# A change to a kernel

A Trainium2 kernel in raw Bass. Each change is traced through the code before it is run; then its result is given, and at the end why.

## The inputs

From the reference program:

~~~python
kernel_name = 'mk_seq_preln_d2_jaxref_r8_3889a9'
~~~

The reference program's inputs, by name, type and shape:

~~~text
L0_attn_x: float32 [4, 512, 256]
L0_attn_w_project: float32 [768, 256]
L0_attn_w_out: float32 [256, 256]
L0_ffn_router_w: float32 [2048, 256]
L0_ffn_router_b: float32 [2048]
L0_ffn_expert_w: float32 [8, 256, 256]
L0_ffn_expert_b: float32 [8, 256]
L1_attn_w_qkv: float32 [3072, 256]
L1_attn_w_proj: float32 [256, 2048]
L1_ffn_gate_W_packed: int32 [2048, 128]
L1_ffn_gate_scales: float32 [2048, 8]
L1_ffn_up_W_packed: int32 [2048, 128]
L1_ffn_up_scales: float32 [2048, 8]
L1_ffn_down_W_packed: int32 [256, 1024]
L1_ffn_down_scales: float32 [256, 64]
~~~

## The kernel

This version passes the check below. Parts that the changes do not touch are left out, as marked.

~~~python
from contextlib import ExitStack
from itertools import chain, islice
import numpy as np
import concourse.bass as bass
from concourse import mybir
F32 = mybir.dt.float32
F32R = mybir.dt.float32r
BF16 = mybir.dt.bfloat16
I32 = mybir.dt.int32
ALU = mybir.AluOpType
ACT = mybir.ActivationFunctionType
AX_X = mybir.AxisListType.X
P = 128
B = 4
S = 512
D = 256
KC = D // P
G = S // P
BANK = 512
EPS = 1e-5
class Store:
    def __init__(self, nc, stack):
        self.nc, self.stack = nc, stack
    def sb(self, name, shape, dt, side="left"):
        return self.stack.enter_context(self.nc.sbuf_tensor(name, shape, dt, side=side))
    def sem(self, name):
        return self.stack.enter_context(self.nc.semaphore(name))
def reach(eng, sem, value):
    if not (isinstance(value, int) and value <= 0):
        eng.wait_ge(sem, value)
def wait_alone(eng, sem, value, passed):
    eng.wait_ge(sem, value)
    eng.sem_inc(passed, 1)
# ... lines 34 to 46 left out
E = 8
EO = E * D
# ... lines 49 to 58 left out
class Dequant:
    def __init__(self, st, stage, passed_sp, tag):
        self.passed_sp = passed_sp
        words = stage[:, :, :].rearrange("p a n -> p (a n)").bitcast(I32)
# ... lines 63 to 67 left out
        self.load = [st.sem(f"load_unit{n}_{tag}") for n in (0, 1)]
        self.step = st.sem(f"dequant_{tag}")
    def fetch(self, sp, n, parity, w, s):
        if not isinstance(n, int) or n >= 2:
            wait_alone(sp, self.step, DQ * (n - 1), self.passed_sp)
        sp.dma_start(self.packed[parity], w).then_inc(self.load[parity], 16)
        for k in range(8):
            rows = self.scales[parity][16 * k:16 * (k + 1), :]
            sp.dma_start(rows, s[k:k + 1, :].to_broadcast([16, UC])).then_inc(self.load[parity], 16)
    def pieces(self, dve, n, parity, use, w_lo, w_hi):
        p, mag, code = self.packed[parity], self.mag[:, :, :], self.code
        s = self.scales[parity].rearrange("p (o n) -> p o n", o=1).to_broadcast([P, 2, UC])
        def made(k, ins):
            def piece():
                reach(dve, self.step, DQ * n + k)
                if k == 0:
                    dve.wait_ge(self.load[parity], 16 * 9 * (use + 1))
# ... lines 85 to 87 left out
        return [made(k, ins) for k, ins in enumerate([
# ... lines 89 to 96 left out
            lambda: dve.tensor_tensor(i32, i32, self.sign, ALU.bitwise_xor),
            lambda: dve.tensor_scalar(w_hi, mag, 0.5, None, ALU.mult),
            lambda: dve.scalar_tensor_tensor(w_lo, mag, 0.5, w_hi, ALU.mult, ALU.subtract),
        ])]
H0 = 16
HD0 = D // H0
HG = 4
# ... lines 104 to 110 stand in the diff
    return [
        [(a, 3, k) for k in range(4)],
        [(b, 3, k) for k in range(4)],
        [(a, 2, k) for k in range(3)] + [(a, 0, 0)],
        [(b, 2, k) for k in range(3)] + [(b, 0, 0)],
        [(a, 1, 0), (a, 1, 1), (b, 1, 0), (b, 1, 1)],
# ... lines 117 to 123 stand in the diff
        return work[:1] + [("turn", g)] + work[1:]
    m = max_work(2)
    prepared = m[:2] + PREPARE[:2] + m[2:3] + PREPARE[2:4] + m[3:4] + PREPARE[4:] + m[4:5]
    before = [] if first else [("proj", 0), ("proj", 1)]
    return [
        [("v", 0), ("v", 1), ("turn", 1)] + (m + before if last else prepared + before[:1] + m[5:8] + before[1:] + m[8:]),
        behind_turn(2, max_work(3)),
# ... lines 131 to 133 left out
def in_group(work, den, projects):
    cut = [0] + [round(len(work) * f) for f in (.1, .3, .4, .6, .7, .9, 1)]
    w = [[("work", x) for x in work[a:b]] for a, b in zip(cut, cut[1:])]
    norm = [("norm", q) for q in range(G)] if den else []
# ... lines 138 to 146 left out
def layer0_attention(nc, glob, A):
    X, ps, ident, identb = glob["X"], glob["ps"], glob["ident"], glob["identb"]
    passed_dve, passed_pool, passed_sp = glob["passed"]
    scratch_q, scratch_k = glob["scratch_q"], glob["scratch_k"]
    with ExitStack() as stack:
        st = Store(nc, stack)
        w_f = st.sb("w0_f", [P, KC, 3 * D], F32)
        w_hi = st.sb("w0_hi", [P, KC, 3 * D], BF16)
# ... lines 155 to 160 stand in the diff
        rstd = st.sb("rstd0", [P, G], F32)
        half = st.sb("half0", [P, G], F32)
        xn = st.sb("xn0", [P, G, D], F32)
        xT_hi = st.sb("xT0_hi", [P, KC, S], BF16)
        xT_lo = st.sb("xT0_lo", [P, KC, S], BF16)
        qk_hi = st.sb("qk_hi", [P, 4, S], BF16)
        qk_lo = st.sb("qk_lo", [P, 4, S], BF16)
        qs = st.sb("qs", [SHIFT + 2, H0, S], BF16)
        ks = st.sb("ks", [SHIFT + 2, H0, S], BF16)
        v = st.sb("v0", [P, G, H0, HB], F32)
        bm = st.sb("bm", [P, H0 // 2, 20], F32)
        mx = st.sb("mx", [P, H0, G], F32)
        mt_hi = st.sb("mt_hi", [HG * G, P], BF16)
        mt_lo = st.sb("mt_lo", [HG * G, P], BF16)
        pt = [st.sb(f"pt{k}", [P, HG, S - P * k], F32) for k in range(G)]
        o_raw = st.sb("o_raw", [P, S], F32)
        rec = st.sb("rec0", [P, S], F32)
        oT = st.sb("oT", [P, NG, S], F32)
        EQ = EO // B
        w_next = st.sb("w_next0", [P, 2, KC, EQ], F32)
        b_next = st.sb("b_next", [2, EQ], F32)
        b_part = st.sb("b_part", [2, 3, EQ], BF16)
        quarters = [(w[:, :, :].rearrange("p c (q n) -> p q c n", q=B)) for w in
                    (glob["rw_hi"], glob["rw_lo"], glob["ew_hi"], glob["ew_lo"])]
        b3_q = glob["stage"][:, :, :].rearrange("r m (q n) -> r q m n", q=B)
        load_next, load_b, s_next, s_b3 = st.sem("load_next0"), st.sem("load_b0"), st.sem("next0"), st.sem("b3")
        NEXT = 9
        STACKED = 16 * 8
        rows_set = st.sem("rows_set")
        x_first, x_rest = st.sem("x_first"), st.sem("x_rest")
        load, load_wo = st.sem("load0"), st.sem("load0_wo")
        const, const_v = st.sem("const0"), st.sem("const0v")
# ... lines 193 to 199 stand in the diff
        s_raw, s_den, s_rec, s_oT = st.sem("raw0"), st.sem("den0"), st.sem("rec0s"), st.sem("oT0")
        MAXB, STB, PVB, SELB = (0, 1), (2, 4), 6, 7
        BATCH_WORK = sum(map(len, bank_work(False, False)))
        def bank(n, width=BANK, off=0):
            return ps[:, n * BANK + off:n * BANK + off + width]
        ST_UNITS = [(0, (0, 1)), (0, (2, 3)), (1, (0, 1)), (1, (2, 3)), (2, (0, 1, 2, 3)), (3, (0, 1, 2, 3))]
# ... lines 206 to 209 left out
        def schedule(b, first, last):
            n = len(START) if first else len(START) - 2 + BATCH_WORK * b
            odd = len(START) % 2
            for g, work in enumerate(bank_work(first, last)):
                yield g, in_group(work, not (first and g == 0), g == 0 and not (first or last)), n, odd
                n, odd = n + len(work), (odd + len(work)) % 2
        LAST_WORK = len(START) - 2 + BATCH_WORK * (B - 1) + sum(map(len, bank_work(False, True)))
        assert BATCH_WORK % 2 == 0, "a batch's work starts in the same bank"
        def all_batches(eng, batch):
            batch(0, True, False)
# ... lines 220 to 225 stand in the diff
                for b in range(B):
                    sp.dma_start(X[:, b, :, :], A["x"][b].rearrange("(g p) d -> p g d", p=P)).then_inc(
                        x_rest if b else x_first, 16)
                    if b:
                        continue
                    sp.dma_start(w_f[:, :, :], A["w_project"].rearrange("(c p) n -> p c n", p=P)).then_inc(load, 16)
                sp.wait_ge(const_v, 1)
# ... lines 233 to 257 stand in the diff
                        sp.dma_start(
# ... lines 259 to 267 stand in the diff
                    for n, name in enumerate(("router_w", "expert_w")):
                        sp.dma_start(w_next[:, n, :, :], A[name].rearrange("(c p) (q n) -> q p c n", p=P, q=B)[b]
                                     ).then_inc(load_next, 16)
                    for n, name in enumerate(("router_b", "expert_b")):
                        sp.dma_start(b_next[n:n + 1, :], A[name].rearrange("o (q n) -> q o n", q=B)[b]
                                     ).then_inc(load_b, 16)
                    for g, order, n, odd in schedule(b, first, last):
                        work = [x for kind, x in order if kind == "work"]
                        if not (last and g == NG - 1):
                            g_next = (g + 1) % NG
# ... lines 278 to 284 stand in the diff
                        wait_alone(sp, rows_set, E + 1, passed_sp)
                    for part in range(3):
                        for m in range(2):
                            sp.dma_start(b3_q[part:part + 1, b, m, :], b_part[m:m + 1, part, :]).then_inc(s_b3, 16)
                all_batches(sp, batch)
# ... lines 290 to 302 stand in the diff
                                   in_=sel[:, :].rearrange("p (h r) -> p h r", r=HB),
                                   compare_op=ALU.not_equal, fill=1.0, base=-HD0,
                                   pattern=[[-HB, HG], [0, HB]], channel_multiplier=1).then_inc(const, 1)
                def split_next(b):
                    def after(n, ins):
                        def piece():
# ... lines 309 to 321 left out
                    return [
# ... lines 323 to 325 left out
                        after(1, lambda: pool.tensor_tensor(r_lo, w_next[:, 0, :, :], r_hi.bitcast(F32), ALU.subtract)),
                        after(2, lambda: pool.tensor_tensor(e_lo, w_next[:, 1, :, :], e_hi, ALU.subtract)),
                        after(3, lambda: pool.tensor_tensor(b_next[:, :], b_next[:, :], b_part[:, 0, :], ALU.subtract)),
                        after(6, lambda: pool.tensor_copy(b_part[:, 1, :], b_next[:, :])),
                        after(7, lambda: pool.tensor_tensor(b_next[:, :], b_next[:, :], b_part[:, 1, :], ALU.subtract)),
                        after(8, lambda: pool.tensor_copy(b_part[:, 2, :], b_next[:, :])),
                    ]
                def root(b):
                    wait_alone(pool, s_mv, G * b + G, passed_pool)
                    pool.tensor_scalar(rstd[:, :], mv[:, :, 1], EPS, None, ALU.add).then_inc(s_rstd, 1)
                    wait_alone(pool, s_rstd, 2 * b + 1, passed_pool)
# ... lines 337 to 347 stand in the diff
                        root(b + 1)
                    for g in range(NG):
                        for u, (kt, heads) in enumerate(ST_UNITS):
                            wait_alone(pool, s_exp, 6 * (NG * b + g) + u + 1, passed_pool)
                            t = pt[kt][:, heads[0]:heads[-1] + 1, 0:P]
                            pool.affine_select(out=t, in_=t, compare_op=ALU.is_ge, fill=0.0, base=0,
                                               pattern=[[0, len(heads)], [1, P]],
                                               channel_multiplier=-1).then_inc(s_msk, 1)
                            if g and u % 2:
                                more()
# ... lines 358 to 368 stand in the diff
                        for a, b_ in ((0, 0), (0, 1), (1, 0)):
                            mm = pe.matmul(out, lhs[a](c), rhs[b_](c), start=(n == 0), stop=(n == 3 * KC - 1))
                            n += 1
                    return mm
                def x_transposed(b, c, out):
                    pe.wait_ge(s_xn, G * b + G)
                    for g in range(G):
                        mm = pe.transpose(out(P, P * g), xn[:, g, P * c:P * (c + 1)], ident[:, :])
                    return mm
                def queries_keys(b, m, out):
                    pe.wait_ge(s_xhi, 2 * b + 2)
                    pe.wait_ge(s_xlo, 2 * b + 2)
                    return three(out(), [lambda c: w_hi[:, c, P * m:P * (m + 1)], lambda c: w_lo[:, c, P * m:P * (m + 1)]],
                                 [lambda c: xT_hi[:, c, :], lambda c: xT_lo[:, c, :]])
                def value_rows(half_, out):
                    for t in (2 * half_, 2 * half_ + 1):
                        mm = three(out(D, D * (t % 2)),
                                   [lambda c: xT_hi[:, c, P * t:P * (t + 1)], lambda c: xT_lo[:, c, P * t:P * (t + 1)]],
                                   [lambda c: w_hi[:, c, 2 * D:], lambda c: w_lo[:, c, 2 * D:]])
                    return mm
                def max_scores(b, g, i, o):
                    if i == 0:
                        pe.wait_ge(s_stk[g], STACKED * (b + 1))
                    blocks = max_units(2 * g + i // 5)[i % 5]
                    i = 0
                    while i < 4:
# ... lines 395 to 398 left out
                        pe.matmul(ps[:, o + P * i:o + P * (i + w)], qs[0:SHIFT, h, P * j:P * (j + 1)],
                                  ks[0:SHIFT, h, P * k0:P * (k0 + w)], start=(i == 0), stop=False, skip_group_check=True)
# ... lines 401 to 404 left out
                def projection(b, half_, out):
                    pe.wait_ge(s_oT, NG * b + NG)
                    for t in (2 * half_, 2 * half_ + 1):
                        for g in range(NG):
                            mm = pe.matmul(out(D, D * (t % 2)), oT[:, g, P * t:P * (t + 1)], wo[:, g, :],
                                           start=(g == 0), stop=(g == NG - 1))
                    return mm
                def turn_max(t, g, out):
                    pe.wait_ge(s_mx, t + 1)
                    return pe.transpose(out(P)[0:HG * G, :],
                                        mx[:, HG * g:HG * (g + 1), :].rearrange("p h j -> p (h j)"), ident[:, :])
                def work(b, n, parity, kind, arg, ahead, t_next=0):
                    reach(pe, s_taken, n - 1)
                    def out(width=BANK, off=0):
                        return bank(MAXB[parity], width, off)
                    mm = {
                        "xT": lambda: x_transposed(ahead, arg, out),
                        "qk": lambda: queries_keys(ahead, arg, out),
                        "v": lambda: value_rows(arg, out),
                        "max": lambda: max_scores(b if arg[0] >= 2 else ahead, arg[0], arg[1], MAXB[parity] * BANK),
                        "turn": lambda: turn_max(t_next, arg, out),
                        "proj": lambda: projection(b - 1, arg, out),
                    }[kind]()
                    mm.then_inc(s_work, 1)
                def score_unit(b, g, u):
                    kt, heads = ST_UNITS[u]
                    t = NG * b + g
                    if u == 0:
                        pe.wait_ge(s_shift, 32 * t + 32)
                    reach(pe, s_exp, 6 * t + u - 1)
                    for i, h in enumerate(heads):
                        c, w = st_col(u, i)
                        h += HG * g
                        mm = pe.matmul(ps[:, c:c + w], ks[:, h, P * kt:P * (kt + 1)], qs[:, h, P * kt:],
                                       start=True, stop=True, skip_group_check=True)
                    mm.then_inc(s_st, 1)
                def values(b, g, kt, values_taken):
                    t = NG * b + g
                    pe.wait_ge(s_msk, 6 * t + (2, 4, 5, 6)[kt])
                    if kt == 0:
                        reach(pe, s_raw, t)
                        if g == 0:
                            pe.wait_ge(s_taken, values_taken)
                    for h in range(HG):
                        mm = pe.matmul(ps[HB * h:HB * (h + 1), PVB * BANK + P * kt:(PVB + 1) * BANK],
                                       v[:, kt, HG * g + h, :], pt[kt][:, h, :],
                                       start=(kt == 0), stop=(kt == G - 1), skip_group_check=True)
                    mm.then_inc(s_pv, 1)
                def denominators(t):
                    pe.wait_ge(s_raw, t + 1)
# ... lines 455 to 463 stand in the diff
                        for kind, arg in order:
                            if kind == "score":
                                score_unit(b, g, arg)
                            elif kind == "den":
                                denominators(t - 1)
                            elif kind == "values":
                                values(b, g, arg, first_n + 2)
                            elif kind == "work":
                                work(b, n + i, (odd + i) % 2, *arg, b + 1, t + 1)
                                i += 1
                all_batches(pe, batch)
                denominators(NG * B - 1)
                for t in range(2):
                    work(B, LAST_WORK + t, (LAST_WORK + t) % 2, "proj", t, None)
            @block.scalar
# ... lines 479 to 496 stand in the diff
                    reach(act, s_pv, G * (t - 1) + kt + 1)
                    c, w = st_col(u, 0)
                    per = BANK // w
                    src = ps[:, c:c + len(heads) // per * BANK].rearrange(
                        "p (h q) -> p h q", h=len(heads))[:, :, 0:w]
                    act.activation(pt[kt][:, heads[0]:heads[-1] + 1, :], src, ACT.Exp).then_inc(s_exp, 1)
                def batch(b, first, last):
                    for g, order, n, odd in schedule(b, first, last):
                        i = 0
                        for kind, arg in order:
                            if kind == "score":
                                exponentials(b, g, arg)
                            elif kind == "work":
                                take(b + 1, n + i, (odd + i) % 2, *arg)
                                i += 1
                        t = NG * b + g
                        act.wait_ge(s_pv, G * t + G)
                        reach(act, s_oT, t)
# ... lines 515 to 517 left out
            def _(dve):
                def statistics(b):
                    dve.wait_ge(*((x_first, 16) if isinstance(b, int) and b == 0 else (x_rest, 16 * (B - 1))))
                    for g in range(G):
                        dve.bn_stats(stats[:, g, :], X[:, b, g, :]).then_inc(s_stat, 1)
                    for g in range(G):
                        wait_alone(dve, s_stat, G * b + g + 1, passed_dve)
                        dve.bn_aggr(mv[:, g, :], stats[:, g, :]).then_inc(s_mv, 1)
                dve.memset(wo[:, :, :], 0.0).then_inc(const_v, 1)
                dve.memset(v[:, :, :, :], 0.0).then_inc(const_v, 1)
# ... lines 528 to 536 stand in the diff
                        dve.tensor_scalar(xn[:, g, :], X[:, b, g, :], mv[:, g, 0:1], rstd[:, g:g + 1],
                                          ALU.subtract, ALU.mult).then_inc(s_xn, 1)
                def take(b, n, parity, kind, arg, ahead, t_next=0):
                    src = bank(MAXB[parity])
                    if kind == "xT":
# ... lines 542 to 549 stand in the diff
                        dve.wait_ge(s_work, n + 1)
                        ins = dve.tensor_copy(v[:, 2 * arg:2 * arg + 2, :, 0:HD0],
                                              src.rearrange("p (t h d) -> p t h d", t=2, d=HD0))
                    elif kind == "turn":
                        dve.wait_ge(s_work, n + 1)
                        reach(dve, s_shift, 32 * t_next)
                        dve.tensor_scalar(mt_hi[:, :], src[0:HG * G, 0:P], -1.0, None, ALU.mult).then_inc(s_mthi, 1)
                        dve.wait_ge(s_mthi, t_next + 1)
                        ins = dve.scalar_tensor_tensor(mt_lo[:, :], src[0:HG * G, 0:P], -1.0, mt_hi[:, :], ALU.mult,
                                                       ALU.subtract)
                    elif kind == "proj":
                        dve.wait_ge(s_work, n + 1)
                        xr = X[:, b - 1, 2 * arg:2 * arg + 2, :]
                        ins = dve.tensor_tensor(xr, src.rearrange("p (t n) -> p t n", t=2), xr, ALU.add)
                    else:
                        g, i = arg
# ... lines 566 to 568 left out
                    ins.then_inc(s_taken, 1)
                    if kind == "xT":
                        dve.wait_ge(s_taken, n + 1)
                        dve.sem_inc(s_xlo, 1)
                    if kind == "max" and arg[1] == 9:
                        row_max(arg[0], n)
                def row_max(g, n):
                    pr = slice(2 * g, 2 * g + 2)
                    dve.wait_ge(s_taken, n + 1)
                    m4 = mx[:, HG * g:HG * (g + 1), :].rearrange("p (r h) j -> p r h j", h=2)
# ... lines 579 to 581 left out
                    dve.tensor_reduce(m4[:, :, :, 1], bm[:, pr, 16:20].rearrange("p r (h k) -> p r h k", h=2), AX_X, ALU.max)
                    dve.tensor_copy(m4[:, :, :, 0], bm[:, pr, 8:16].rearrange("p r (h k) -> p r h k", h=2)[:, :, :, 3])\
                       .then_inc(s_mx, 1)
                def normalise(t, g, q):
                    dve.wait_ge(s_den, t + 1)
                    dve.reciprocal(rec[:, P * q:P * (q + 1)], bank(SELB, P, P * q)).then_inc(s_rec, 1)
                    if q == G - 1:
# ... lines 589 to 594 stand in the diff
                    if not last:
                        statistics(b + 1)
                    for g, order, n, odd in schedule(b, first, last):
                        i = 0
                        for kind, arg in order:
                            if kind == "norm":
                                normalise(NG * b + g - 1, (g - 1) % NG, arg)
                            elif kind == "work":
                                take(b, n + i, (odd + i) % 2, *arg, b + 1, NG * b + g + 1)
# ... lines 604 to 607 left out
                for q in range(G):
                    normalise(NG * B - 1, NG - 1, q)
# ... lines 610 to 613 left out
ZERO_STEP = 2.0 ** -100
# ... lines 615 to 621 left out
def layer0_mixture(nc, glob, A):
    X, ps, ident = glob["X"], glob["ps"], glob["ident"]
    passed_dve, passed_pool, _ = glob["passed"]
    with ExitStack() as stack:
        st = Store(nc, stack)
        rw_hi, rw_lo, ew_hi, ew_lo = (glob[n] for n in ("rw_hi", "rw_lo", "ew_hi", "ew_lo"))
        b3 = glob["stage"][0:4, :, :]
        q_next = st.sb("q_next", [P, KC, NW // B], F32)
        p_next = st.sb("p_next", [P, H1 // B, D], F32)
        wq_q = [w[:, :, :].rearrange("p c (q n) -> p q c n", q=B) for w in (glob["wq_hi"], glob["wq_lo"])]
        wp_q = [w[:, :, :].rearrange("p (q h) n -> p q h n", q=B) for w in (glob["wp_hi"], glob["wp_lo"])]
        ones4 = st.sb("ones4", [4, P], BF16)
        ties = st.sb("ties", [P, E, P], BF16)
        mag = st.sb("mag_logits", [P, E, D], BF16)
# ... lines 636 to 639 left out
        xn = st.sb("xn1", [P, 4, D], F32)
        xr_hi = st.sb("xr_hi", [P, KC, S], F32R)
        xr_lo = st.sb("xr_lo", [P, KC, S], F32R)
        xf = st.sb("xf", [P, KC, S], F32)
        xb_hi = [st.sb(f"xb_hi{n}", [P, KC, P], BF16) for n in range(2)]
        xb_lo = [st.sb(f"xb_lo{n}", [P, KC, P], BF16) for n in range(2)]
        lg = [st.sb(f"lg{n}", [P, E, D], F32) for n in range(2)]
        far, wt = st.sb("far", [P, E, D], F32), st.sb("wt", [P, E, D], F32)
        s4, h4 = st.sb("s4", [P, 4, D], F32), st.sb("h4", [P, 4, D], F32)
        h2, a2, c2 = (st.sb(n, [P, 2, D], F32) for n in ("h2", "a2", "c2"))
        m1, n1, c1, m2, both, mid = (st.sb(n, [P, D], F32) for n in ("m1", "n1", "c1", "m2", "both", "mid"))
        cw = [st.sb(f"cw{n}", [P, E], F32) for n in range(2)]
        load_next, s_next, const = st.sem("load_next1"), st.sem("next1"), st.sem("const1")
# ... lines 653 to 664 left out
        def over_experts(a, experts=E):
            return a[:, :].rearrange("p (o n) -> p o n", o=1).to_broadcast([P, experts, D])
        def all_batches(eng, batch):
            batch(0, True, False)
            with eng.Fori(1, B - 1) as b:
# ... lines 670 to 674 left out
        with nc.Block() as block:
            @block.sync
            def _(sp):
                def batch(b, first, last):
                    reach(sp, s_next, NEXT * b)
                    sp.dma_start(q_next[:, :, :], A["w_qkv"].rearrange("(c p) (q n) -> q p c n", p=P, q=B)[b]
                                 ).then_inc(load_next, 16)
                    sp.dma_start(p_next[:, :, :], A["w_proj"].rearrange("(q h p) n -> q p h n", p=P, q=B)[b]
                                 ).then_inc(load_next, 16)
                all_batches(sp, batch)
            @block.gpsimd
            def _(pool):
                pool.memset(half[:, :], -0.5).then_inc(const, 1)
                pool.memset(ones4[:, :], 1.0).then_inc(const, 1)
                for e in range(E):
                    pool.tensor_scalar(ties[:, e, :], glob["identb"][:, :], tie_break(e), None, ALU.mult).then_inc(const, 1)
                def split_next(b, k):
                    wait_alone(pool, s_next_hi, 2 * b + k + 1, passed_pool)
                    w, (hi, lo) = ((q_next, wq_q), (p_next, wp_q))[k]
                    pool.tensor_tensor(lo[:, b], w[:, :, :], hi[:, b], ALU.subtract).then_inc(s_next, 1)
                def tile_low(n, t):
                    wait_alone(pool, s_xbhi, n + 1, passed_pool)
                    pool.tensor_tensor(xb_lo[t % 2][:, :, :], xf[:, :, P * t:P * (t + 1)], xb_hi[t % 2][:, :, :],
                                       ALU.subtract).then_inc(s_xblo, 1)
                def from_middle(n, t):
                    wait_alone(pool, s_top, TOP * n + TOP, passed_pool)
                    if not isinstance(n, int) or n:
                        wait_alone(pool, s_cw, E * n, passed_pool)
                    pool.tensor_tensor(wt[:, :, :], lg[t % 2][:, :, :], over_experts(mid), ALU.subtract).then_inc(s_mid, 1)
# ... lines 704 to 717 left out
            def _(pe):
                pe.wait_ge(const, 2 + E)
                def products(out, x_hi, x_lo, w_hi, w_lo, cols, bias):
                    pe.matmul(out, ones4[:, :], bias, start=True, stop=False)
                    for c in range(KC):
                        pe.matmul(out, x_hi(c), w_hi[:, c, cols], start=False, stop=False)
                        pe.matmul(out, x_hi(c), w_lo[:, c, cols], start=False, stop=False)
                        mm = pe.matmul(out, x_lo(c), w_hi[:, c, cols], start=False, stop=(c == KC - 1))
                    return mm
                def x_transposed(b):
                    pe.wait_ge(s_xn, 4 * b + 4)
                    reach(pe, s_lg, NU * 4 * b)
                    for c in range(KC):
# ... lines 731 to 733 left out
                def router(b, n, t):
# ... lines 735 to 737 left out
                    tok = slice(P * t, P * (t + 1))
                    for u in range(NU):
                        reach(pe, s_lg, NU * (n - 1) + u + 1)
                        cols = slice(BANK * u, BANK * (u + 1))
                        products(bank(u), lambda c: xr_hi[:, c, tok], lambda c: xr_lo[:, c, tok], rw_hi, rw_lo, cols,
                                 b3[:, 0, cols]).then_inc(s_rt, 1)
                    for u in range(NU):
                        pe.wait_ge(s_abs, NU * n + u + 1)
                        for e in (2 * u, 2 * u + 1):
                            mm = pe.matmul(bank(u, D, D * (e % 2)), ties[:, e, :], mag[:, e, :], start=False, stop=True,
                                           skip_group_check=True)
                        mm.then_inc(s_pert, 1)
                def experts(n, t):
                    pe.wait_ge(s_xbhi, n + 1)
                    pe.wait_ge(s_xblo, n + 1)
                    for u in range(NU):
                        reach(pe, s_c, E * (n - 1) + 2 * (u + 1))
                        cols = slice(BANK * u, BANK * (u + 1))
# ... lines 756 to 768 left out
            def _(act):
                def x_parts(b):
                    reach(act, s_xblo, 4 * b)
                    for c in range(KC):
# ... lines 773 to 775 left out
                def tile_high(b, n, t):
                    act.wait_ge(s_xhi, 4 * b + 4)
                    reach(act, s_u, NU * (n - 1))
                    act.activation(xb_hi[t % 2][:, :, :], xf[:, :, P * t:P * (t + 1)], ACT.Copy).then_inc(s_xbhi, 1)
                def logits(n, t):
# ... lines 781 to 784 left out
                    for u in range(NU):
                        act.wait_ge(s_pert, NU * n + u + 1)
                        if u == 0:
                            reach(act, s_mid, n - 1)
                            reach(act, s_far, n - 1)
# ... lines 790 to 813 left out
            def _(dve):
                dve.wait_ge(const, 2)
# ... lines 816 to 821 left out
                def normalised(b):
                    dve.wait_ge(s_rstd, 2 * b + 2)
                    for j in range(4):
                        dve.tensor_scalar(xn[:, j, :], X[:, b, j, :], mv[:, j, 0:1], rstd[:, j:j + 1],
                                          ALU.subtract, ALU.mult).then_inc(s_xn, 1)
                def x_low(b):
                    for c in range(KC):
                        dve.wait_ge(s_xhi, 4 * b + 2 * c + 2)
                        dve.tensor_tensor(xr_lo[:, c, :], xf[:, c, :], xr_hi[:, c, :].bitcast(F32), ALU.subtract).then_inc(s_xlo, 1)
# ... lines 831 to 858 left out
                def from_second(n, t):
                    dve.tensor_tensor(far[:, :, :], lg[t % 2][:, :, :], over_experts(m2), ALU.subtract).then_inc(s_far, 1)
                def token_weights(n, t):
                    dve.wait_ge(s_far, n + 1)
                    dve.wait_ge(s_wt, n + 1)
                    for e in range(E):
                        dve.scalar_tensor_tensor(wt[:, e, :], far[:, e, :], 0.0, wt[:, e, :], ALU.is_ge, ALU.mult,
                                                 accum_out=cw[t % 2][:, e:e + 1]).then_inc(s_cw, 1)
                def weigh(b, n, t):
                    c_t = cw[t % 2]
                    dve.wait_ge(s_cw, E * n + E)
                    x = X[:, b, t, :]
                    for u in range(NU):
                        dve.wait_ge(s_u, NU * n + u + 1)
                        for e in (0, 1):
                            dve.scalar_tensor_tensor(x, bank(4 + u, D, D * e), c_t[:, 2 * u + e:2 * u + e + 1], x,
                                                     ALU.mult, ALU.add).then_inc(s_c, 1)
                            dve.wait_ge(s_c, E * n + 2 * u + e + 1)
# ... lines 877 to 901 left out
def layer1_attention(nc, glob, A):
    X, ps, ident = glob["X"], glob["ps"], glob["ident"]
    passed_dve, passed_pool, passed_sp = glob["passed"]
    with ExitStack() as stack:
        st = Store(nc, stack)
# ... lines 907 to 937 left out
        const, const_v = st.sem("const2"), st.sem("const2v")
        s_stat, s_mv, s_rstd = st.sem("stat2"), st.sem("mv2s"), st.sem("rstd2s")
        s_xn, s_tp, s_xhi, s_xlo = st.sem("xn2s"), st.sem("tp2"), st.sem("xhi2"), st.sem("xlo2")
        s_qk, s_qkhi, s_qklo = st.sem("qk1"), st.sem("qk1hi"), st.sem("qk1lo")
# ... lines 942 to 957 left out
        with nc.Block() as block:
# ... lines 959 to 968 left out
            def _(pool):
                pool.memset(half[:, :], -0.5).then_inc(const, 1)
                pool.memset(mask[:, :], -1.0e30).then_inc(const, 1)
                for m in range(P // 8):
                    pool.wait_ge(const, 2 + m)
                    mk = mask[:, :].rearrange("p (b q) -> p b q", q=8)
                    pool.affine_select(out=mk, in_=mk, compare_op=ALU.not_equal, fill=0.0, base=-8 * m,
                                       pattern=[[0, 4], [-1, 8]], channel_multiplier=1).then_inc(const, 1)
# ... lines 977 to 980 left out
            def _(pe):
                pe.wait_ge(const, 2 + P // 8)
# ... lines 983 to 996 left out
                def queries_keys(g, tiles):
                    pe.wait_ge(s_xhi, 2 * g + 2)
                    pe.wait_ge(s_xlo, 2 * g + 2)
                    for m in tiles:
# ... lines 1001 to 1005 left out
                        three(bank(m % 2),
                              [lambda c: wq_hi[:, c, w:w + P], lambda c: wq_lo[:, c, w:w + P]],
                              [lambda c: xT_hi[:, c, :], lambda c: xT_lo[:, c, :]], KC).then_inc(s_qk, 1)
                def values(g):
                    reach(pe, s_res, 2 * g)
                    for j in range(NB):
                        wv = [w[:, :, :].rearrange("p c (k n) -> p c k n", k=KV)[:, :, :, (HQ + 1) * HD1:]
                              for w in (wq_hi, wq_lo)]
                        three(bank(4 + j).rearrange("p (k n) -> p k n", k=KV),
                              [lambda c: xT_hi[:, c, P * j:P * (j + 1)], lambda c: xT_lo[:, c, P * j:P * (j + 1)]],
                              [lambda c: wv[0][:, c, :, :], lambda c: wv[1][:, c, :, :]], KC).then_inc(s_v, 1)
# ... lines 1017 to 1052 left out
                pe.wait_ge(const_v, 2)
# ... lines 1054 to 1065 left out
            def _(act):
# ... lines 1067 to 1072 left out
                def queries_keys_high(g, tiles):
                    for m in tiles:
                        act.wait_ge(s_qk, NM * g + m + 1)
                        act.activation(qk_hi[:, m // (HQ + 1), m % (HQ + 1), :], bank(m % 2),
                                       ACT.Copy).then_inc(s_qkhi, 1)
# ... lines 1078 to 1108 left out
            def _(dve):
                def softmax_a(g, j):
# ... lines 1111 to 1124 left out
                    dve.tensor_tensor(s[:, :, :], s[:, :, :],
                                      m[:, :].rearrange("p (h o) -> p h o", o=1).to_broadcast([P, H1, T8]),
                                      ALU.subtract).then_inc(s_sma, 1)
                    yield
                def softmax_b(g, j):
# ... lines 1130 to 1143 left out
                    for o in range(OC):
                        rows = slice(T8 * o, T8 * (o + 1))
                        dve.transpose(pT[j % 2][rows, :, o, :],
                                      s[rows, :, :].rearrange("p (k h) q -> p k (h q)", k=KV)).then_inc(s_smb, 1)
                        yield
                def outputs_lo(g, j):
                    n = NB * g + j
                    for k in range(KV):
                        dve.wait_ge(s_ohi, KV * n + k + 1)
                        dve.tensor_tensor(o_tile(oT_lo, j, k), bank(4 + k).rearrange("p (n q) -> p n q", q=T8),
                                          o_tile(oT_hi, j, k), ALU.subtract).then_inc(s_olo, 1)
                        yield
                def queries_keys_low(g):
                    for m in range(NM):
                        dve.wait_ge(s_qkhi, NM * g + m + 1)
                        k, h = m // (HQ + 1), m % (HQ + 1)
                        dve.tensor_tensor(qk_lo[:, k, h, :], bank(m % 2), qk_hi[:, k, h, :],
                                          ALU.subtract).then_inc(s_qklo, 1)
# ... lines 1162 to 1168 left out
                def normalised(g):
                    dve.wait_ge(s_rstd, 2 * g + 2)
                    for b in range(B):
                        dve.tensor_scalar(xn[:, b, :], X[:, b, g, :], mv[:, b, 0:1], rstd[:, b:b + 1],
                                          ALU.subtract, ALU.mult).then_inc(s_xn, 1)
                def x_low(g):
                    for c in range(KC):
                        dve.wait_ge(s_xhi, 2 * g + c + 1)
                        dve.tensor_tensor(xT_lo[:, c, :].rearrange("p (o b q) -> p b o q", b=B, q=8),
                                          bank(4 + c).rearrange("p (b o q) -> p b o q", b=B, q=8),
                                          xT_hi[:, c, :].rearrange("p (o b q) -> p b o q", b=B, q=8),
                                          ALU.subtract).then_inc(s_xlo, 1)
                statistics(0)
                for n in range(2):
                    dve.memset(pT[n][:, :, :, :], 0.0).then_inc(const_v, 1)
# ... lines 1184 to 1216 left out
def layer1_mlp(nc, glob, A):
    X, ps, ident = glob["X"], glob["ps"], glob["ident"]
    passed_dve, passed_pool, passed_sp = glob["passed"]
    with ExitStack() as stack:
        st = Store(nc, stack)
        w_hi = [glob[n] for n in ("gate_hi", "up_hi", "ew_hi")]
        w_lo = [glob[n] for n in ("gate_lo", "up_lo", "ew_lo")]
# ... lines 1224 to 1237 left out
        const = st.sem("const3")
# ... lines 1239 to 1251 left out
        with nc.Block() as block:
# ... lines 1253 to 1257 left out
            def _(pool):
                pool.memset(half[:, :], -0.5).then_inc(const, 1)
# ... lines 1260 to 1263 left out
            def _(pe):
                pe.wait_ge(const, 1)
# ... lines 1266 to 1347 left out
            def _(dve):
# ... lines 1349 to 1354 left out
                def normalised(b):
                    dve.wait_ge(s_rstd, 2 * b + 2)
                    for t in range(4):
                        dve.tensor_scalar(xn[:, t, :], X[:, b, t, :], mv[:, t, 0:1], rstd[:, t:t + 1],
                                          ALU.subtract, ALU.mult).then_inc(s_xn, 1)
                def x_low(b):
                    for c in range(2):
                        dve.wait_ge(s_xhi, 2 * b + c + 1)
                        dve.tensor_tensor(xT_lo[:, c, :], bank(2 * XPAIR + c), xT_hi[:, c, :], ALU.subtract).then_inc(s_xlo, 1)
# ... lines 1364 to 1374 left out
                def low(n, m):
                    dve.wait_ge(s_ihi, n + 1)
                    reach(dve, s_dn, n - 1)
                    dve.tensor_tensor(it_lo[m % 2][:, :], it[m % 2][:, :], it_hi[m % 2][:, :], ALU.subtract).then_inc(s_ilo, 1)
# ... lines 1379 to 1411 left out
def build(nc, A, out, phases=(1, 2, 3, 4)):
    with ExitStack() as stack:
        st = Store(nc, stack)
# ... lines 1415 to 1421 left out
        glob = {
            "passed": [st.sem(f"passed_{n}") for n in ("dve", "pool", "sp")],
            "rw_hi": layer0.sb("rw_hi", [P, KC, EO], F32R, "right"), "rw_lo": layer0.sb("rw_lo", [P, KC, EO], F32R, "right"),
            "ew_hi": st.sb("ew_hi", [P, KC, EO], BF16), "ew_lo": st.sb("ew_lo", [P, KC, EO], BF16),
            "stage": st.sb("stage", [P, 2, EO], BF16),
            "X": X, "ps": ps, "ident": ident, "identb": identb,
            "scratch_q": nc.dram_tensor("scratch_q", [2, D, S], BF16, kind="Internal").ap(),
            "scratch_k": nc.dram_tensor("scratch_k", [2, D, S], BF16, kind="Internal").ap(),
# ... lines 1430 to 1454 left out
        with nc.Block() as block:
            @block.sync
            def _(sp):
                for b in range(B):
                    sp.dma_start(out[b].rearrange("(g p) d -> p g d", p=P), X[:, b, :, :]).then_inc(stored, 16)
                sp.wait_ge(stored, 16 * B)
def layouts(L0_attn_x, L0_attn_w_project, L0_attn_w_out, L0_ffn_router_w, L0_ffn_router_b, L0_ffn_expert_w,
            L0_ffn_expert_b, L1_attn_w_qkv, L1_attn_w_proj, L1_ffn_gate_W_packed, L1_ffn_gate_scales,
            L1_ffn_up_W_packed, L1_ffn_up_scales, L1_ffn_down_W_packed, L1_ffn_down_scales):
    E, O = L0_ffn_expert_b.shape
# ... lines 1465 to 1495 left out
~~~

## The check

Each version is built for the chip and then run in the instruction-level simulator with its race detector on. The run must end, and the outputs must be finite and agree with the reference within bounds. A version can fail by a data race, a semaphore race, a deadlock, NaN or inf, wrong values, a read of memory that it has not written, or a refusal by the build. The simulator fills memory that was never written with NaN and refuses most reads of bytes that still belong to an earlier tile.

## Change 1, to the kernel above

~~~diff
--- before.py
+++ after.py
@@ -104,7 +104,7 @@
 NG = H0 // HG
 HB = 32
 STK = 4 * HD0
-SHIFT = 96
+SHIFT = STK
 NEG = -3.0e38
 def max_units(pair):
     a, b = 2 * pair, 2 * pair + 1
@@ -117,7 +117,8 @@
     ]
 def max_work(g):
     return [("max", (g, n)) for n in range(10)]
-PREPARE = [("xT", 0), ("xT", 1), ("qk", 0), ("qk", 1), ("qk", 2), ("qk", 3)]
+QK_ORDER = (0, 2, 1, 3)
+PREPARE = [("xT", 0), ("xT", 1)] + [("qk", m) for m in QK_ORDER]
 START = PREPARE + max_work(0) + max_work(1)[:2] + [("turn", 0)] + max_work(1)[2:]
 def bank_work(first, last):
     def behind_turn(g, work):
@@ -155,6 +156,7 @@
         w_lo = st.sb("w0_lo", [P, KC, 3 * D], BF16)
         wo = st.sb("wo0", [P, NG, D], F32)
         maskneg = st.sb("maskneg", [P, P], BF16)
+        ones_row = st.sb("ones_row", [H0 * G, P], BF16)
         sel = st.sb("sel0", [P, P], F32)
         stats = st.sb("stats0", [P, G, 6], F32)
         mv = st.sb("mv0", [P, G, 2], F32)
@@ -193,7 +195,8 @@
         wsplit_hi, wsplit_lo = st.sem("wsplit0_hi"), st.sem("wsplit0_lo")
         s_stat, s_mv, s_rstd = st.sem("stat0"), st.sem("mv0s"), st.sem("rstd0s")
         s_xn, s_xhi, s_xlo, s_qkhi = st.sem("xn0s"), st.sem("xhi0"), st.sem("xlo0"), st.sem("qkhi")
-        s_scr, s_stk = st.sem("scr"), [st.sem(f"stack{g}") for g in range(NG)]
+        s_scr, s_stk = [st.sem(f"scr{n}") for n in (0, 1)], [st.sem(f"stack{g}") for g in range(NG)]
+        s_ones = st.sem("ones_rows")
         s_work, s_taken, s_mx = st.sem("bank_work"), st.sem("bank_taken"), st.sem("row_max")
         s_mthi, s_shift = st.sem("mthi"), st.sem("shift")
         s_st, s_exp, s_msk, s_pv = st.sem("scoreT"), st.sem("expd"), st.sem("masked"), st.sem("pv0")
@@ -220,6 +223,14 @@
             with eng.Fori(1, B - 1) as b:
                 batch(b, False, False)
             batch(B - 1, False, True)
+        def stack_rows(eng, g, which):
+            heads = slice(HG * g, HG * (g + 1))
+            for n in which:
+                scr, dst, hi_lo_rows = ((scratch_q, qs, ((0, 2), (1, 3))), (scratch_k, ks, ((0, 1), (2, 3))))[n]
+                for part, rows in enumerate(hi_lo_rows):
+                    for r in rows:
+                        eng.dma_start(dst[HD0 * r:HD0 * (r + 1), heads, :],
+                                      scr[part].rearrange("(h d) t -> d h t", d=HD0)[:, heads, :]).then_inc(s_stk[g], 16)
         with nc.Block() as block:
             @block.sync
             def _(sp):
@@ -233,25 +244,19 @@
                 for h in range(HG):
                     sp.dma_start(wo[HB * h:HB * h + HD0, :, :],
                                  A["w_out"].rearrange("(g i d) n -> i d g n", i=HG, d=HD0)[h]).then_inc(load_wo, 16)
-                def copy_parts(b, qk_work):
-                    for g in range(NG):
+                def copy_parts(b, qk_work, half_):
+                    for g in (2 * half_, 2 * half_ + 1):
                         if not (isinstance(b, int) and b == 0):
                             wait_alone(sp, s_stk[g], STACKED * b, passed_sp)
                     for n, scr in enumerate((scratch_q, scratch_k)):
+                        m = 2 * n + half_
+                        sp.wait_ge(s_taken, qk_work[m] + 1)
                         for part, buf in enumerate((qk_hi, qk_lo)):
-                            sp.wait_ge(s_taken, qk_work[2 * n + 1] + 1)
-                            sp.dma_start(scr[part].rearrange("(m p) t -> p m t", p=P),
-                                         buf[:, 2 * n:2 * n + 2, :]).then_inc(s_scr, 16)
-                    wait_alone(sp, s_scr, 64 * b + 64, passed_sp)
+                            sp.dma_start(scr[part, P * half_:P * (half_ + 1), :], buf[:, m, :]).then_inc(s_scr[half_], 16)
                 def stack_group(b, g):
+                    wait_alone(sp, s_scr[g // 2], 64 * b + 64, passed_sp)
                     reach(sp, s_st, 6 * (NG * (b - 1) + g + 1))
-                    heads = slice(HG * g, HG * (g + 1))
-                    for scr, dst, hi_lo_rows in ((scratch_q, qs, ((0, 2), (1, 3))), (scratch_k, ks, ((0, 1), (2, 3)))):
-                        for part, rows in enumerate(hi_lo_rows):
-                            for r in rows:
-                                sp.dma_start(dst[HD0 * r:HD0 * (r + 1), heads, :],
-                                             scr[part].rearrange("(h d) t -> d h t", d=HD0)[:, heads, :]
-                                             ).then_inc(s_stk[g], 16)
+                    stack_rows(sp, g, (0, 1))
                 def shift_group(t, g, turned):
                     for part, (buf, done, count) in enumerate(((mt_hi, s_mthi, t + 1), (mt_lo, s_taken, turned + 1))):
                         sp.wait_ge(done, count)
@@ -259,9 +264,15 @@
                             qs[SHIFT + part:SHIFT + part + 1, HG * g:HG * (g + 1), :].rearrange(
                                 "o h (j q) -> o (h j) q", q=P),
                             buf[:, :]).then_inc(s_shift, 16)
-                copy_parts(0, [START.index(("qk", m)) for m in range(4)])
-                for g in range(NG):
-                    stack_group(0, g)
+                sp.wait_ge(const, 1)
+                for r in (SHIFT, SHIFT + 1):
+                    sp.dma_start(ks[r:r + 1, :, :].rearrange("o h (j q) -> o (h j) q", q=P), ones_row[:, :]
+                                 ).then_inc(s_ones, 16)
+                for half_ in range(2):
+                    copy_parts(0, [START.index(("qk", m)) for m in range(4)], half_)
+                    wait_alone(sp, s_scr[half_], 64, passed_sp)
+                    for g in (2 * half_, 2 * half_ + 1):
+                        stack_rows(sp, g, (0,))
                 shift_group(0, 0, START.index(("turn", 0)))
                 def batch(b, first, last):
                     reach(sp, s_next, NEXT * b)
@@ -278,7 +289,8 @@
                             shift_group(NG * b + g + 1, g_next, n + work.index(("turn", g_next)))
                         if not last:
                             if g == 0:
-                                copy_parts(b + 1, [n + work.index(("qk", m)) for m in range(4)])
+                                for half_ in range(2):
+                                    copy_parts(b + 1, [n + work.index(("qk", m)) for m in range(4)], half_)
                             stack_group(b + 1, g)
                     wait_alone(sp, s_next, NEXT * b + NEXT, passed_sp)
                     if first:
@@ -290,13 +302,11 @@
                 sp.wait_ge(s_b3, 96 * B)
             @block.gpsimd
             def _(pool):
-                for e in range(E):
-                    pool.memset(glob["stage"][0:4, 0, D * e:D * (e + 1)], -e * ZERO_STEP).then_inc(rows_set, 1)
-                pool.memset(glob["stage"][0:4, 1, :], 0.0).then_inc(rows_set, 1)
+                pool.memset(ones_row[:, :], 1.0).then_inc(const, 1)
                 pool.memset(half[:, :], -0.5).then_inc(const, 1)
                 pool.memset(maskneg[:, :], 0.0).then_inc(const, 1)
                 pool.memset(sel[:, :], 0.0).then_inc(const, 1)
-                pool.wait_ge(const, 3)
+                pool.wait_ge(const, 4)
                 pool.affine_select(out=maskneg[:, :], in_=maskneg[:, :], compare_op=ALU.is_ge, fill=NEG, base=0,
                                    pattern=[[-1, P]], channel_multiplier=1).then_inc(const, 1)
                 pool.affine_select(out=sel[:, :].rearrange("p (h r) -> p h r", r=HB),
@@ -337,11 +347,9 @@
                     pool.tensor_tensor(rstd[:, :], rstd[:, :], half[:, :], ALU.pow).then_inc(s_rstd, 1)
                 root(0)
                 pool.wait_ge(s_rstd, 2)
-                pool.memset(ks[SHIFT:SHIFT + 2, :, :], 1.0).then_inc(const, 1)
-                pool.wait_ge(const, 6)
-                pool.memset(ks[STK:SHIFT, :, :], 0.0).then_inc(const, 1)
-                pool.wait_ge(const, 7)
-                pool.memset(qs[STK:SHIFT, :, :], 0.0).then_inc(const, 1)
+                for e in range(E):
+                    pool.memset(glob["stage"][0:4, 0, D * e:D * (e + 1)], -e * ZERO_STEP).then_inc(rows_set, 1)
+                pool.memset(glob["stage"][0:4, 1, :], 0.0).then_inc(rows_set, 1)
                 def batch(b, first, last):
                     more = work_between(split_next(b))
                     if not last:
@@ -358,11 +366,7 @@
                 all_batches(pool, batch)
             @block.tensor
             def _(pe):
-                pe.wait_ge(wsplit_hi, 1)
-                pe.wait_ge(wsplit_lo, 1)
-                pe.wait_ge(const, 5)
-                pe.wait_ge(const_v, 3)
-                pe.wait_ge(load_wo, 16 * HG)
+                pe.wait_ge(const, 6)
                 def three(out, lhs, rhs):
                     n = 0
                     for c in range(KC):
@@ -455,9 +459,13 @@
                     reach(pe, s_rec, G * t)
                     pe.matmul(bank(SELB), sel[:, :], o_raw[:, :], start=True, stop=True).then_inc(s_den, 1)
                 for n, (kind, arg) in enumerate(START):
-                    if n == len(PREPARE):
-                        pe.wait_ge(const, 8)
+                    if n == KC:
+                        pe.wait_ge(wsplit_hi, 1)
+                        pe.wait_ge(wsplit_lo, 1)
                     work(0, n, n % 2, kind, arg, 0)
+                pe.wait_ge(s_ones, 32)
+                pe.wait_ge(const_v, 3)
+                pe.wait_ge(load_wo, 16 * HG)
                 def batch(b, first, last):
                     for g, order, n, odd in schedule(b, first, last):
                         t, i, first_n = NG * b + g, 0, n
@@ -479,18 +487,21 @@
             def _(act):
                 act.wait_ge(load, 16)
                 act.activation(w_hi[:, :, :], w_f[:, :, :], ACT.Copy).then_inc(wsplit_hi, 1)
-                act.wait_ge(const_v, 3)
                 def take(b, n, parity, kind, arg):
                     if kind == "xT":
                         act.wait_ge(s_work, n + 1)
                         act.activation(xT_hi[:, arg, :], bank(MAXB[parity]), ACT.Copy).then_inc(s_xhi, 1)
                     if kind == "qk":
                         act.wait_ge(s_work, n + 1)
-                        reach(act, s_scr, 64 * b)
+                        reach(act, s_scr[arg % 2], 64 * b)
                         act.activation(qk_hi[:, arg, :], bank(MAXB[parity]), ACT.Copy,
                                        scale=(HD0 ** -0.5 if arg < 2 else 1.0)).then_inc(s_qkhi, 1)
                 for n, (kind, arg) in enumerate(START):
                     take(0, n, n % 2, kind, arg)
+                for half_ in range(2):
+                    act.wait_ge(s_scr[half_], 64)
+                    for g in (2 * half_, 2 * half_ + 1):
+                        stack_rows(act, g, (1,))
                 def exponentials(b, g, u):
                     t, (kt, heads) = NG * b + g, ST_UNITS[u]
                     act.wait_ge(s_st, 6 * t + u + 1)
@@ -528,9 +539,6 @@
                 dve.wait_ge(const_v, 2)
                 dve.memset(v[:, :, :, HD0:HD0 + 1], 1.0).then_inc(const_v, 1)
                 statistics(0)
-                dve.wait_ge(load, 16)
-                dve.wait_ge(wsplit_hi, 1)
-                dve.tensor_tensor(w_lo[:, :, :], w_f[:, :, :], w_hi[:, :, :], ALU.subtract).then_inc(wsplit_lo, 1)
                 def normalised(b):
                     dve.wait_ge(s_rstd, 2 * b + 2)
                     for g in range(G):
@@ -542,8 +550,8 @@
                         dve.wait_ge(s_xhi, 2 * ahead + arg + 1)
                         ins = dve.tensor_tensor(xT_lo[:, arg, :], src, xT_hi[:, arg, :], ALU.subtract)
                     elif kind == "qk":
-                        dve.wait_ge(s_qkhi, 4 * ahead + arg + 1)
-                        reach(dve, s_scr, 64 * ahead)
+                        dve.wait_ge(s_qkhi, 4 * ahead + QK_ORDER.index(arg) + 1)
+                        reach(dve, s_scr[arg % 2], 64 * ahead)
                         ins = dve.scalar_tensor_tensor(qk_lo[:, arg, :], src, (HD0 ** -0.5 if arg < 2 else 1.0),
                                                        qk_hi[:, arg, :], ALU.mult, ALU.subtract)
                     elif kind == "v":
@@ -589,6 +597,9 @@
                         dve.wait_ge(s_rec, G * (t + 1))
                         dve.tensor_tensor(oT[:, g, :], o_raw[:, :], rec[:, :], ALU.mult).then_inc(s_oT, 1)
                 normalised(0)
+                dve.wait_ge(load, 16)
+                dve.wait_ge(wsplit_hi, 1)
+                dve.tensor_tensor(w_lo[:, :, :], w_f[:, :, :], w_hi[:, :, :], ALU.subtract).then_inc(wsplit_lo, 1)
                 for n, (kind, arg) in enumerate(START):
                     take(0, n, n % 2, kind, arg, 0)
                 def batch(b, first, last):
~~~

### Trace

Step 1. The diff in order.
- `SHIFT` goes 96 → 64, so `qs` and `ks` become [66, 16, 512].
- The `qk` work order becomes 0, 2, 1, 3.
- New `ones_row` [64, 128] BF16.
- `s_scr` becomes two semaphores; new `s_ones`.
- New `stack_rows`, issued by SP or ACT.
- `copy_parts` is split by half, and the scratch wait moves into `stack_group`.
- The SP start adds two ones DMAs and stacks only q rows.
- Pool writes `ones_row` first, `const` totals change, the `stage` memsets move after `root(0)`, and the `ks`/`qs` memsets go.
- PE start waits are reduced and moved.
- ACT drops its `const_v` wait and issues the k stacks.
- DVE uses `QK_ORDER.index(arg)` and moves the `w_lo` split after `normalised(0)`.

Step 2. Rows of `qs`/`ks`. Stack rows are `HD0 * r` for r = 0..3: partitions 0-63. Shift rows are 64 and 65. `score_unit` reads `ks[:, h, ...]` and `qs[:, h, ...]`, now 66 partitions. Is any of them unwritten? 0-63 come from stacks. `qs` 64-65 come from `shift_group`, waited by `s_shift, 32 * t + 32`. `ks` 64-65 come from the ones DMAs, waited by `pe.wait_ge(s_ones, 32)` before the first batch. No padding gap remains, so the removed zero memsets have no reader. `max_scores` reads `[0:SHIFT]`, exactly the stacks.

Step 3. Does K = 64 at partition 0 bring a new bank danger? The max matmuls all start at partition 0. The skill page on PSUM names different row tiles of one tiling mode as colliding; printed operands use row start 0 only. The lines of the mask matmul (401 to 404) are left out. No second row tile appears in print.

Step 4. `ones_row` DMA. Source is [64, 128], destination row is 16 heads × 4 × 128 = 64 × 128 elements, both BF16. The partition comes from dim 0 of the destination, and no later dim steps a partition. Its write is `memset(ones_row, 1.0)`, Pool's first `const` increment, and SP waits for `const` 1. Only Pool increments `const`, and the skill calls its queue strict FIFO per core, so the first count belongs to the first memset. Starting at partition 65 is a matter for a compute engine, while this is a DMA.

Step 5. `const` counts: ones 1, half 2, maskneg 3, sel 4, two selects 5 and 6. `pool.wait_ge(const, 4)` covers maskneg, sel and half before the selects and `root(0)`. `pe.wait_ge(const, 6)` covers the finished `maskneg` and `sel`. The old waits for 6, 7 and 8 are gone with their increments, so none hangs.

Step 6. `stage` memsets moved. Nine increments still reach `rows_set`, and `wait_alone(sp, rows_set, E + 1, passed_sp)` precedes the `b3_q` DMAs of batch 0. Pool issues them before its batches and they need nothing from SP beyond `root(0)`. `root(0)` needs `s_mv`, made by `statistics(0)`. This order terminates.

Step 7. Work order. START: xT at 0, 1; qk0 at 2, qk2 at 3, qk1 at 4, qk3 at 5. ACT increments `s_qkhi` in that order; DVE waits `4 * ahead + QK_ORDER.index(arg) + 1`: qk2 waits 2, qk1 waits 3. In a middle batch PREPARE[2:4] is 0, 2 and PREPARE[4:] is 1, 3, the same sequence. For ahead = 2, qk1 waits 8 + 3 = 11, right.

Step 8. Copies. Half 0: m = 0 (q) and 2 (k), waiting `s_taken` 3 and 4. Half 1: m = 1 and 3, waiting 5 and 6. Channels `P * half_` onward hold heads 8·half to 8·half+7, which are groups 2·half and 2·half+1. Four DMAs give 64 per half per batch. `s_taken` also carries the ACT writes of `qk_hi`, since DVE waited `s_qkhi`. Source and destination are both [128, 512].

Step 9. Could a later copy fill `s_scr` early? The batch-1 copies of half 0 are issued after the START `wait_alone(sp, s_scr[half_], 64)`. Batch 2's follow `stack_group(1, 0)`, which waited 128; half 1's follow `stack_group(1, 2)`. Each full total is seen before new increments, in every Fori trip as in the last.

Step 10. Buffer reuse. Batch 1's qk0 overwrites `qk_hi[:, 0]` after ACT `reach(act, s_scr[0], 64)`, and `qk_lo` after DVE `s_scr[0]` 64. `arg % 2` maps 0, 2 to half 0 and 1, 3 to half 1, matching the reader. Scratch DRAM is overwritten only after `wait_alone(sp, s_stk[g], STACKED * b, ...)` for both groups of that half; the other half touches other rows.

Step 11. Two queues on `s_stk[g]`. For batch 0, SP gives q: 2 parts × 2 rows = 4 DMAs = 64; ACT gives k: 64. The sum is 128 = `STACKED`. The skill warns that a shared semaphore's partial count identifies nothing, but the waits are for 128, the entire set. Batch-1 increments come only after SP sees 128 in `copy_parts(1, ...)`, so no foreign increment can help meet it. ACT's DMAs read scratch after `act.wait_ge(s_scr[half_], 64)`. Later `s_scr` increments need `s_stk` at 128, hence ACT's stacks, hence ACT's wait passed. The ones DMAs write rows 64-65, disjoint from ACT's. A plain copy from ACT is HWDGE and legal.

Step 12. Deadlock at the start? ACT's START takes are only xT and qk, work 0-5; none needs `s_stk`. After them ACT waits `s_scr`, fed by SP from `s_taken` up to 6. PE reaches work 6 (max) and waits `s_stk[0]`, fed by SP and ACT. SP's half 1 needs `s_taken` 5 and 6, which PE has already supplied. `shift_group(0, 0)` comes later, and PE needs it only in batch 0. The cycle is absent.

Step 13. `wsplit`. DVE: statistics, `normalised(0)`, then the split after `load` and `wsplit_hi`. PE waits both at n = KC = 2, before qk0. xT work 0 and 1 need only `s_xn`; `reach(pe, s_taken, n - 1)` at n = 1 waits 0. At n = 2 DVE has done the split before its first take, so PE proceeds. The ACT copy waits only `load`.

Step 14. Dropped or delayed waits. ACT's `const_v` 3 guarded `wo` and `v` memsets; printed ACT lines touch neither. PE waits `const_v` 3 and `load_wo` after START, before `values` and `projection`, and START has neither kind. `v` copies are on DVE, after its `const_v` 2 wait.

Step 15. SP middle trip, b = 1, g = 0: `copy_parts(2, ...)`, then `stack_group(2, 0)` waits `s_scr[0]` 192 and `s_st` 6 · (4 + 1) = 30, the batch-1 group-0 scores, before overwriting `qs`. At g = 2 it waits `s_scr[1]` 192. `copy_parts` sits after the shift in program order, needing only work of list g = 0. The shift rows keep the same protection, since SP has already waited that group's previous scores.

Step 16. Space: 256 bytes more per partition; the printed tensors come to roughly 192 KiB with some allocations left out, so the total cannot be formed.

Step 17. The riskiest new access is the ACT-issued k stack into `ks` beside SP's q stack on one semaphore; `pe.wait_ge(s_stk[g], STACKED * (b + 1))` with the full 128 closes it, and SP's `wait_alone` on `s_stk` closes the next round. No fault was found; the forecast is a pass, with residual doubt over left-out lines.

Verdict before the run: it passes the check (chance of passing: 85 in 100).

### Result

The version passed the check. It also gave the right result on a Trainium2 chip.

## Why change 1 passed

A near version deadlocked:

~~~text
DeadlockException: Deadlock detected!
simulate(): machine quiescent with 5 timeline(s) still parked — deadlock:
  Core 0: DVE waits for ACT, ACT waits for PE, PE waits for DVE.
  The program has branches, so an instruction said to be still to come may never run.
  Core 0: DVE is stuck at I-3122 (EventSemaphore, just before kernel.py:554): qkhi (Sem123) is 6 and must be >= 7. ACT I-2582 (Activation, kernel.py:496) would add 1, but comes 1 instruction after I-2581, where ACT is stuck; 5 more instructions would add to it.
[cut]
~~~

From that version to this one:

~~~diff
--- before.py
+++ after.py
@@ -118,5 +118,6 @@
 def max_work(g):
     return [("max", (g, n)) for n in range(10)]
-PREPARE = [("xT", 0), ("xT", 1), ("qk", 0), ("qk", 2), ("qk", 1), ("qk", 3)]
+QK_ORDER = (0, 2, 1, 3)
+PREPARE = [("xT", 0), ("xT", 1)] + [("qk", m) for m in QK_ORDER]
 START = PREPARE + max_work(0) + max_work(1)[:2] + [("turn", 0)] + max_work(1)[2:]
 def bank_work(first, last):
@@ -550,5 +551,5 @@
                         ins = dve.tensor_tensor(xT_lo[:, arg, :], src, xT_hi[:, arg, :], ALU.subtract)
                     elif kind == "qk":
-                        dve.wait_ge(s_qkhi, 4 * ahead + arg + 1)
+                        dve.wait_ge(s_qkhi, 4 * ahead + QK_ORDER.index(arg) + 1)
                         reach(dve, s_scr[arg % 2], 64 * ahead)
                         ins = dve.scalar_tensor_tensor(qk_lo[:, arg, :], src, (HD0 ** -0.5 if arg < 2 else 1.0),
~~~

`s_qkhi` only counts; it does not say which `qk` tile ACT wrote. ACT increments it in work order, now 0, 2, 1, 3, so DVE must wait for a tile's position. `4 * ahead + QK_ORDER.index(arg) + 1` does so: with `ahead` 1, qk0, qk2, qk1 and qk3 wait for 5, 6, 7 and 8.

The near version had the same order but waited for `4 * ahead + arg + 1`. With `ahead` 1, qk2 asks for 4 + 2 + 1 = 7. START gave 4 and qk0 and qk2 bring 6, which is the message's "is 6 and must be >= 7". The next qk increment is that of qk1. In `prepared`, `m[3:4]` stands between `PREPARE[2:4]` and `PREPARE[4:]`, so qk1 is two works after qk2. PE's `reach(pe, s_taken, n - 1)` then needs the take of qk2 on which DVE is parked. That is the cycle of DVE, ACT and PE in the message.

START hides the error: qk1 directly follows qk2, at work 4, where PE needs only `s_taken` 3, already given by xT0, xT1 and qk0. The third increment arrives.

The deciding rule comes from the code's counts, confirmed by the message.

The trace in hindsight. The forecast was right. Step 7 decided it: qk2 waits 2, qk1 waits 3, and 11 for qk1 at `ahead` 2, all recounted as correct. It did not examine what a wait by `arg` would do.

Step 12 is false in "which PE has already supplied": `s_taken` is incremented by DVE's `ins.then_inc(s_taken, 1)`. For a work item PE supplies `s_work`, and at work 6 it has `s_taken` 5 assured, not 6; DVE can still reach 6 because work 5 is issued.

The pass settles the space sum and the mask matmul, for the simulator's check and, by the stated chip run, for a right result. Steps 3 and 16 rested partly on left-out lines.

To carry over. When a change reorders work items whose completions share one counting semaphore, recompute each consumer's wait from the item's position in the new order, and test it in the interleaved loop list as well as in the start list.
